# A change to a kernel

A Trainium2 kernel in raw Bass. Each change is traced through the code before it is run; then its result is given, and at the end why.

## The inputs

The reference program's inputs, by name, type and shape:

~~~text
x: float32 [8, 128, 128]
ctx_1024: float32 [8, 77, 128]
mask_1x1xSxS2_bk1: bool [1, 1, 128, 77]
L0_attn_ln_gamma: float32 [128]
L0_attn_ln_beta: float32 [128]
L0_attn_w_qkv: float32 [128, 384]
L0_attn_b_qkv: float32 [384]
L0_attn_w_out: float32 [128, 128]
L0_attn_b_out: float32 [128]
L0_xattn_Wq: float32 [128, 128]
L0_xattn_Wkv: float32 [128, 256]
L0_xattn_Wp: float32 [128, 128]
L0_xattn_bp: float32 [128]
L0_xattn_ln_g: float32 [8]
L0_xattn_ln_b: float32 [8]
L0_ffn_gate_w: float32 [8, 128]
L0_ffn_down_w: float32 [8, 64, 128]
L0_ffn_down_b: float32 [8, 64]
L0_ffn_up_w: float32 [8, 128, 64]
L0_ffn_up_b: float32 [8, 128]
L1_attn_ln_w: float32 [128]
L1_attn_ln_b: float32 [128]
L1_attn_r_w1: float32 [128, 64]
L1_attn_r_b1: float32 [64]
L1_attn_r_w2: float32 [64, 1]
L1_attn_r_b2: float32 [1]
L1_attn_Wq: float32 [128, 128]
L1_attn_bq: float32 [128]
L1_attn_Wk: float32 [128, 128]
L1_attn_bk: float32 [128]
L1_attn_Wv: float32 [128, 128]
L1_attn_bv: float32 [128]
L1_attn_Wo: float32 [128, 128]
L1_attn_bo: float32 [128]
L1_attn_in_w: float32 [128, 512]
L1_attn_conv_w: float32 [256, 4]
L1_attn_conv_b: float32 [256]
L1_attn_xproj_w: float32 [256, 40]
L1_attn_dt_w: float32 [8, 256]
L1_attn_dt_b: float32 [256]
L1_attn_A_log: float32 [256, 16]
L1_attn_Dp: float32 [256]
L1_attn_out_w: float32 [256, 128]
L1_xattn_W_q: float32 [128, 128]
L1_xattn_W_k: float32 [128, 128]
L1_xattn_W_v: float32 [128, 128]
L1_xattn_W_o: float32 [128, 128]
L1_ffn_gate_w: float32 [128, 8]
L1_ffn_Wg: float32 [8, 128, 256]
L1_ffn_Wu: float32 [8, 128, 256]
L1_ffn_Wd: float32 [8, 256, 128]
~~~

## The kernel

This version passes the check below. Parts that the changes do not touch are left out, as marked.

~~~python
from contextlib import ExitStack
import math
import numpy as np
import concourse.bass as bass
from concourse import mybir
F32 = mybir.dt.float32
BF16 = mybir.dt.bfloat16
U8 = mybir.dt.uint8
ALU = mybir.AluOpType
ACT = mybir.ActivationFunctionType
AX = mybir.AxisListType
B, T, D = 8, 128, 128
H, HD = 16, 8
G = 4
J = H // G
NU = B * G
NC = 77
VW = 32
HB = B // 2
E0, BN = 8, 64
KSEL = T // 4
TS = T - KSEL
DC, DS, DTR = 4, 16, 8
DIN = 2 * D
NH = DIN // 128
# ... lines 26 to 30 left out
class Ring:
    def __init__(self, banks, full, copied, jobs):
        self.banks, self.full, self.copied, self.jobs = banks, full, copied, jobs
        self.index = {name: n for n, name in enumerate(jobs)}
        self.filled = self.emptied = 0
    def fill(self, pe, name):
        n, size = self.filled, len(self.banks)
        assert self.jobs[n] == name, (self.jobs[n], name)
        if n >= size:
            pe.wait_ge(self.copied, n - size + 1)
        self.filled += 1
        return self.banks[n % size]
    def take(self, reader, name):
        n = self.emptied
        assert self.jobs[n] == name, (self.jobs[n], name)
        reader.wait_ge(self.full, n + 1)
        self.emptied += 1
        return self.banks[n % len(self.banks)]
    def wait_copied(self, eng, *names):
        eng.wait_ge(self.copied, max(self.index[n] for n in names) + 1)
    def drain(self, pe):
        if self.filled:
            pe.wait_ge(self.copied, self.filled)
# ... lines 54 to 62 left out
class Attention:
    def __init__(self, sem, name, nk, scale, kM, V, Wo, XB, Xout, masked=False):
        self.nk, self.scale, self.kM, self.V = nk, scale, kM, V
# ... lines 66 to 94 left out
ACT_JOBS = (["ctxT.0", "ctxT.1", "x0T.0", "x0T.1", "q1.0", "k1.0", "q1.1", "k1.1"]
            + ["x1T.0", "down3T", "up3T", "gate3T", "x1T.1", "k2.0", "k2.1", "q2T.0", "q2T.1"]
            + ["x2T.0"] + [f"hid.{t}.{c}" for c in range(2) for t in range(4)]
            + ["xnT.0", "xnT.1", "router.0", "router.1", "srow.0", "srow.1", "W5T", "xprojT", "Wdt.0", "Wdt.1", "k5.0", "k5.1", "v5.0", "v5.1", "xpT.0", "xpT.1"]
            + ["qa", "ka", "permT.0", "permT.1"] + [f"conv.{h}.{c}" for h in range(2) for c in range(2)]
            + [f"delta.{h}.{c}" for h in range(2) for c in range(2)] + [f"z.{h}.{c}" for h in range(2) for c in range(2)]
# ... lines 101 to 107 stand in the diff
        _build(nc, ctx, a, out)
def _build(nc, ctx, a, out):
    def sb(name, shape, dt=F32):
        return ctx.enter_context(nc.sbuf_tensor(name, shape, dt))
    def sem(name):
        return ctx.enter_context(nc.semaphore(name))
    PS = ctx.enter_context(nc.psum_tensor("PS", [128, 8, 512], F32))
    ident = sb("ident", [128, 128])
    identb = sb("identb", [128, 128], BF16)
    before = sb("before", [128, 128])
    after = sb("after", [128, 128])
    colnum = sb("colnum", [128, 128])
# ... lines 120 to 128 stand in the diff
    table_out = sb("table_out", [128, 8])
    gamma1 = sb("gamma1", [128, 1]); beta1 = sb("beta1", [128, 1])
    Wqkv1 = sb("Wqkv1", [128, 3 * D]); bqk1 = sb("bqk1", [128, 2]); bv1 = sb("bv1", [128, D])
    Wo1 = sb("Wo1", [128, D]); bo1 = sb("bo1", [128, D])
    Wq2 = sb("Wq2", [128, D]); Wkv2 = sb("Wkv2", [128, 2 * D]); Wp2 = sb("Wp2", [128, D]); bp2 = sb("bp2", [128, D])
# ... lines 134 to 152 left out
    inw4 = sb("inw4", [128, 2 * DIN]); convw = sb("convw", [128, DIN, DC]); convb = sb("convb", [128, NH])
    convin = sb("convin", [128, DC, DIN])
    xprojT = sb("xprojT", [DTR, NH, 128])
    Wdt = sb("Wdt", [128, NH, DIN])
    xproj = sb("xproj", [128, NH, DTR + 2 * DS]); dtw = sb("dtw", [DTR, DIN]); dtb = sb("dtb", [128, NH])
    Alog = sb("Alog", [128, NH, DS]); Aneg = sb("Aneg", [128, NH, DS]); Dp = sb("Dp", [128, NH])
    outw4 = sb("outw4", [128, NH, D])
    gate6 = sb("gate6", [128, E1])
    X = [sb(f"X{i}", [128, B, D]) for i in range(2)]
    XH = sb("XH", [128, B, D])
    XB = sb("XB", [128, B, D])
    xT = sb("xT", [128, B, T])
    ctxT = sb("ctxT", [128, B, NC])
    qT = sb("qT", [128, B, T])
    big = sb("big", [128, J * B * T + B * H * VW])
    kM1 = big[:, 0:J * B * T].rearrange("p (j b t) -> p j b t", j=J, b=B)
    V1 = big[:, J * B * T:].rearrange("p (b h w) -> p b h w", b=B, h=H)
    kM2 = sb("kM2", [128, J, B, NC]); V2full = sb("V2", [128, B * H * VW]); V2 = V2full[0:NC].rearrange("p (b h w) -> p b h w", b=B, h=H)
    kM5 = sb("kM5", [128, J, B, NC]); V5 = sb("V5", [NC, B, H, VW])
    mb1 = sb("mb1", [128, J]); sc2 = sb("sc2", [128, J]); sh2 = sb("sh2", [128, J]); mb4 = sb("mb4", [128, J])
    qc = sb("qc", [128, B, D]); sq = sb("sq", [128, B, D])
# ... lines 174 to 176 left out
    att = sb("att", [128, 2 * H * T])
    PT = att[:].rearrange("p (i g j t) -> p i g j t", i=2, g=G, j=J)
    mxp = sb("mxp", [128, 3, G, 32]); negsel = sb("negsel", [128, J, T], BF16); selc = sb("selc", [128, J])
# ... lines 180 to 188 left out
    dring = Ring([4, 5, 6, 7], sem("dve_bank_full"), sem("dve_bank_copied"), DVE_JOBS)
# ... lines 190 to 192 left out
    def event(name):
        if name not in ev:
            ev[name] = sem(name)
        return ev[name]
# ... lines 197 to 211 left out
    loads = {
# ... lines 213 to 236 left out
        "bc4": [(posbias[TS:T, :], row(a["L1_attn_bo"], KSEL))],
        "ssm": [(inw4[:], a["L1_attn_in_w"]),
                (convw[:], a["L1_attn_conv_w"].rearrange("(o n) c -> o n c", o=1).to_broadcast([128, DIN, DC])),
                (convb[:], a["L1_attn_conv_b"].rearrange("(h p) -> p h", p=128)),
                (xproj[:], a["L1_attn_xproj_w"].rearrange("(h p) n -> p h n", p=128)),
# ... lines 242 to 255 left out
    W768 = B * TS
    du = untransposed[:].rearrange("p (h n) -> p h n", h=NH)
    xc = V2full[:, 0:NH * W768].rearrange("p (h n) -> p h n", h=NH)
    zs = V2full[:, NH * W768:2 * NH * W768].rearrange("p (h n) -> p h n", h=NH)
    delta = big[:, 0:2 * W768].rearrange("p (h n) -> p h n", h=NH)
    def spare(t):
        return t[:].rearrange("p b d -> p (b d)")[:, 0:W768]
# ... lines 263 to 276 stand in the diff
    sp_relu = big[:, 8 * W768:10 * W768].rearrange("p (h n) -> p h n", h=NH)
    PADT = DC - 1 + T
    xpT = sb("xpT", [128, B, PADT])
    hrT = big[0:D // 2, 2 * B * T:3 * B * T].rearrange("p (b t) -> p b t", b=B)
    Srow = big[:, 0:B * T].rearrange("p (b t) -> p b t", b=B)
    scol = sb("scol", [128, B]); gt = big[:, B * T:2 * B * T].rearrange("p (b t) -> p b t", b=B); eq = V2full[:, 2 * NH * W768:2 * NH * W768 + B * T].rearrange("p (b t) -> p b t", b=B)
    rank = sb("rank", [128, B]); ties = sb("ties", [128, B]); sel = sb("sel", [128, B]); unsel = sb("unsel", [128, B]); cumU = sb("cumU", [128, B])
    pos = sb("pos", [128, B]); posa = sb("posa", [128, B])
    Perm = gt; PermT = eq
    qTa = ctxT[:].rearrange("p b t -> p (b t)")[:, 0:B * KSEL].rearrange("p (b k) -> p b k", b=B); kMa = att[:, 1536:1536 + J * B * KSEL].rearrange("p (j b k) -> p j b k", j=J, b=B); va = R[:, 0:2, :]
    Pa = convw[:].rearrange("p n c -> p (n c)").rearrange("p (n k) -> p n k", k=KSEL)
    PaT = XB[:].rearrange("p b d -> p (b d)").rearrange("p (n k) -> p n k", k=KSEL)
    mxa = sb("mxa", [128, 2 * H]); sma = sb("sma", [128, 2 * H])
# ... lines 290 to 299 stand in the diff
    g8 = sb("g8", [8, 8]); m8 = sb("m8", [8, 1]); c8 = sb("c8", [8, 8]); t64 = sb("t64", [8, 8, 8]); e64 = sb("e64", [8, 8, 8])
    r8 = sb("r8", [8, 8]); cT = sb("cT", [128, 8]); cexp = sb("cexp", [128, 4, B])
    aff = sb("aff", [128, B, E1]); am = sb("am", [128, B])
    hidE = [big[:, i * NI * B * T:(i + 1) * NI * B * T].rearrange("p (i n) -> p i n", i=NI) for i in range(2)]
    Wg6 = V2full[:, 0:E1 * IW].rearrange("p (e n) -> p e n", e=E1)
    Wu6 = V2full[:, E1 * IW:2 * E1 * IW].rearrange("p (e n) -> p e n", e=E1)
    Wd6 = big[:, 2 * NI * B * T:2 * NI * B * T + E1 * NI * D].rearrange("p (e n) -> p e n", e=E1 * NI)
    silu6 = [kM2flat[:, i * 512:(i + 1) * 512] for i in range(4)]
    block = ctx.enter_context(nc.Block())
    @block.sync
    def _(sp):
# ... lines 311 to 316 stand in the diff
        sp.dma_start(Wd6, a["L1_ffn_Wd"].rearrange("e (i p) d -> p (e i) d", p=128)).then_inc(experts_loaded, 16)
        for c in range(2):
            sp.wait_ge(event("out_ready"), c + 1)
            sp.dma_start(out.rearrange("b t d -> t b d")[:, c * HB:(c + 1) * HB, :],
                         X[0][:, c * HB:(c + 1) * HB, :]).then_inc(stored, 16)
        sp.wait_ge(stored, 32)
    @block.gpsimd
    def _(pool):
        P_ = nc.gpsimd
        def step(ins):
            pool.wait_ge(pool_step.sem, pool_step.then(ins))
        def affine(t, op, pattern, multiplier=1):
            return P_.affine_select(out=t, in_=t, compare_op=op, fill=1.0, base=0, pattern=pattern,
                                    channel_multiplier=multiplier)
        P_.memset(ident[:], 0.0)
        P_.memset(neg_half[:], -0.5)
        P_.memset(half_bh[:], -0.5)
        P_.memset(upb3[:], 0.0).then_inc(event("upb_zero"), 1)
        step(P_.memset(eps_col[:], EPS))
        affine(ident[:], ALU.not_equal, [[-1, 128]]).then_inc(const_ready, 1)
        pool.wait_ge(const_ready, 1)
# ... lines 338 to 344 stand in the diff
        affine(identb[:], ALU.not_equal, [[-1, 128]])
        affine(before[:], ALU.is_ge, [[1, 128]], -1)
        affine(after[:], ALU.is_ge, [[-1, 128]])
        affine(earlier[:], ALU.is_ge, [[-1, 8], [1, 8]], 0)
        def value_ones(*values):
            for v in values:
                ins = P_.memset(v[:, :, :, HD:VW], 0.0)
            step(ins)
            for v in values:
                ins = P_.memset(v[:, :, :, HD:HD + 1], 1.0)
            ins.then_inc(event("v_ones"), 1)
        powers = Count(ln_rstd)
        def rstds():
            for c in range(2):
                pool.wait_ge(ln_var, powers.n + 1)
                h = slice(c * HB, (c + 1) * HB)
                powers.then(P_.tensor_tensor(out=rstd[:, h], in0=ve[:, h], in1=neg_half[:], op=ALU.pow))
        def attention_pool(at, later=None):
            for b in range(B):
                pool.wait_ge(at.eps_ready, b + 1)
                P_.tensor_tensor(out=rstd[:, b:b + 1], in0=ve[:, b:b + 1], in1=neg_half[:, 0:1], op=ALU.pow)\
# ... lines 366 to 368 left out
        def wide(bias):
            return bias[:].rearrange("p (o n) -> p o n", o=1).to_broadcast([128, B, D])
        rstds()
        P_.iota(colnum[:], pattern=[[1, 128]], base=0, channel_multiplier=0, allow_small_or_imprecise_dtypes=True)
        P_.iota(slot_base[:], pattern=[[0, 1]], base=TS, channel_multiplier=1, allow_small_or_imprecise_dtypes=True)
        P_.memset(xpT[:, :, 0:DC - 1], 0.0)
# ... lines 375 to 382 stand in the diff
            dring.wait_copied(pool, "kv.3")
            P_.tensor_tensor(out=sq[0:NC], in0=qc[0:NC], in1=qc[0:NC], op=ALU.mult).then_inc(event("k_sq"), 1)
        k_parts = iter(K_PARTS)
        def key_rstds():
# ... lines 387 to 390 left out
            P_.tensor_tensor(out=hr1[0:NC, n], in0=hvar[0:NC, n], in1=half_bh[0:NC, 0:n.stop - n.start], op=ALU.pow)\
                .then_inc(event("k_rstd"), 1)
        def residual1():
            loaded(pool, "x0", "x1", "a1")
            step(P_.tensor_tensor(out=XB[:], in0=X[0][:], in1=X[0][:], op=ALU.add))
            P_.tensor_tensor(out=XB[:], in0=XB[:], in1=wide(bo1), op=ALU.add).then_inc(at1.xb_ready, 1)
        def residual2():
            loaded(pool, "l2")
            P_.tensor_tensor(out=XB[:], in0=X[1][:], in1=wide(bp2), op=ALU.add).then_inc(at2.xb_ready, 1)
# ... lines 400 to 405 left out
        pool.wait_ge(aring.full, aring.index["k2.1"] + 1)
        P_.tensor_tensor(out=sq[:, 0:HB], in0=qc[:, 0:HB], in1=qc[:, 0:HB], op=ALU.mult).then_inc(event("q_sq"), 1)
        pool.wait_ge(at1.x_ready, B)
        residual2()
# ... lines 410 to 418 stand in the diff
            pool.wait_ge(event("ve4_ready"), c + 1)
            P_.tensor_tensor(out=rstd4[:, h], in0=ve4[:, h], in1=neg_half[:], op=ALU.pow).then_inc(event("rstd4_ready"), 1)
        for c in range(2):
            h = slice(c * HB, (c + 1) * HB)
            P_.tensor_tensor(out=rstd[:, h], in0=ve[:, h], in1=neg_half[:], op=ALU.pow).then_inc(event("rstd3_ready"), 1)
        pool.wait_ge(event("equal_scores"), 1)
        P_.tensor_tensor(out=eq, in0=eq, in1=before[:].rearrange("p (o t) -> p o t", o=1).to_broadcast([128, B, T]),
# ... lines 426 to 429 left out
        P_.tensor_tensor(out=qGa, in0=qTa.rearrange("p (o b) k -> p o b k", o=1).to_broadcast([128, G, B, KSEL]),
                         in1=groupmask[:].rearrange("p (g o q) -> p g o q", o=1, q=1).to_broadcast([128, G, B, KSEL]),
                         op=ALU.mult).then_inc(event("qa_copies"), 1)
        aring.wait_copied(pool, "conv.1.1")
        for h in range(NH):
            P_.tensor_scalar(out=xD[:, h * W768:(h + 1) * W768], in0=xc[:, h, :], scalar1=Dp[:, h:h + 1], scalar2=None,
# ... lines 436 to 446 stand in the diff
        rstds()
    @block.scalar
    def _(act):
        A_ = nc.scalar.activation
        def step(ins):
            act.wait_ge(act_step.sem, act_step.then(ins))
        def copy_out(name, dst, view, func=ACT.Identity, **kw):
            A_(dst, view(aring.take(act, name)), func, **kw).then_inc(aring.copied, 1)
        def masked(name, dst, view, scale, shift):
            i = aring.take(act, name)
            for j in range(J):
                ins = A_(dst(j), view(i), ACT.Identity, scale=scale[:, j:j + 1],
                         **({"bias": shift[:, j:j + 1]} if shift is not None else {}))
            ins.then_inc(aring.copied, 1)
# ... lines 461 to 466 left out
        def attention_scalar(at, between):
            nk = at.nk
            for i in range(-2, B + 4):
                if 0 <= i - 1 < B:
# ... lines 471 to 473 left out
                    A_(outT[:], bank4(6), ACT.Copy).then_inc(at.outT_copied, 1)
                if -1 <= i < B + 2:
                    lo, hi = (0 if i + 1 < B else T), (2 * T if i >= 2 else T)
                    act.wait_ge(at.flipped_ready, i + 2)
                    A_(flipped[:, i % 2, lo:hi], PS[:, 7, lo:hi], ACT.Copy).then_inc(at.flipped_copied, 1)
                if 0 <= i < B:
                    if i >= 2:
                        act.wait_ge(at.pv_done, i - 1)
                    for g in range(G):
                        act.wait_ge(at.shifted_ready, G * i + g + 1)
                        A_(PT[0:nk, i % 2, g], bank4(at.bank(("exp", i), g), nk), ACT.Exp, scale=at.scale)\
# ... lines 485 to 488 left out
        def table(func):
            k = next(tables)
            A_(table_out[:, k:k + 1], eps_col[:], func)
# ... lines 492 to 517 left out
        A_(hr0[:], hss[:], ACT.Sqrt, scale=1.0 / HD, bias=eps_col[:]).then_inc(event("q_std"), 1)
# ... lines 519 to 524 left out
        A_(g8[:], g8[:], ACT.Exp).then_inc(event("gate3_exp"), 1)
# ... lines 526 to 535 left out
        copy_out("xprojT", xprojT[:], lambda i: PS[0:DTR, i, 0:NH * 128].rearrange("p (h n) -> p h n", h=NH))
        for h in range(NH):
            copy_out(f"Wdt.{h}", Wdt[:, h, :], lambda i: PS[:, i, 0:DIN])
# ... lines 539 to 543 left out
        for c in range(2):
            copy_out(f"xpT.{c}", xpT[:, c * HB:(c + 1) * HB, DC - 1:], bank4, scale=lnwb4[:, 0:1], bias=lnwb4[:, 1:2])
# ... lines 546 to 551 left out
        W384 = HB * TS
        def conv_silu(h, c):
            copy_out(f"conv.{h}.{c}", xc[:, h, c * W384:(c + 1) * W384], lambda i: PS[:, i, 0:W384], ACT.Silu,
# ... lines 555 to 557 left out
        A_(Pa, Pa, ACT.Exp, scale=1 / math.sqrt(HD)).then_inc(event("pa_exp"), 1)
        loaded(act, "ssm")
        A_(Aneg[:], Alog[:], ACT.Exp).then_inc(event("a_exp"), 1)
# ... lines 561 to 563 left out
        for h in range(NH):
            for c in range(2):
                i = aring.take(act, f"delta.{h}.{c}")
                w = slice(c * W384, (c + 1) * W384)
                A_(sp_abs[:, h, w], PS[:, i, 0:W384], ACT.Abs, bias=dtb[:, h:h + 1])
                A_(sp_relu[:, h, w], PS[:, i, 0:W384], ACT.Relu, bias=dtb[:, h:h + 1]).then_inc(aring.copied, 1)
            act.wait_ge(aring.copied, aring.emptied)
            A_(sp_exp[:, h, :], sp_abs[:, h, :], ACT.Exp, scale=-1.0).then_inc(event("sp_exp"), 1)
        for h in range(NH):
            act.wait_ge(event("sp_exp"), h + 1)
            A_(sp_log[:, h, :], sp_exp[:, h, :], ACT.Ln, bias=1.0).then_inc(event("sp_log"), 1)
        table(ACT.Exp)
        for h in range(NH):
            for c in range(2):
                copy_out(f"z.{h}.{c}", zs[:, h, c * W384:(c + 1) * W384], lambda i: PS[:, i, 0:W384], ACT.Copy)
        def decay(n):
            s, h = n // NH, n % NH
            if n < NH:
                act.wait_ge(event("delta_ready"), n + 1)
            if n >= NDA:
                act.wait_ge(event("h_ready"), n - NDA + 1)
# ... lines 585 to 602 stand in the diff
        for c in range(2):
            copy_out(f"q5.{c}", half(qT, c), bank4)
        attention_scalar(at5, {B: lambda: copy_out("x5T.0", half(xT, 0), bank4)})
        for k in range(E1 * NI * 2):
            if k == NI * 2:
                dring.wait_copied(act, "logits6")
                A_(aff[:], aff[:], ACT.Exp).then_inc(event("aff_exp"), 1)
# ... lines 610 to 612 left out
            A_(silu6[k % 4], PS[:, k % 2, :], ACT.Silu).then_inc(event("silu_ready"), 1)
    @block.vector
    def _(dve):
        V_ = nc.vector
        def step(ins):
            dve.wait_ge(dve_step.sem, dve_step.then(ins))
        def take(name):
            return dring.take(dve, name)
# ... lines 621 to 633 left out
        def norm_apply(src, dst, done, c):
            norm_apply.taken += 1
            dve.wait_ge(ln_rstd, norm_apply.taken)
            for b in range(c * HB, (c + 1) * HB):
                ins = V_.tensor_scalar(dst[:, b, :], src[:, b, :], mv[:, b, 0:1], rstd[:, b:b + 1],
                                       ALU.subtract, ALU.mult)
            ins.then_inc(event(done), 1)
        norm_apply.taken = 0
        def centre(W, k):
            w = W.rearrange("p (h d) -> p h d", h=H)
            step(V_.tensor_reduce(wmean[:, k, :], w, axis=AX.X, op=ALU.add))
            step(V_.tensor_scalar(wmean[:, k, :], wmean[:, k, :], 1.0 / HD, None, ALU.mult))
            return V_.tensor_tensor(w, w, wmean[:, k, :].rearrange("p (h o) -> p h o", o=1).to_broadcast([128, H, HD]),
                                    ALU.subtract)
        def head_sums(rows, squares, sums):
            dve.wait_ge(event(squares), 1)
            V_.tensor_reduce(hss[0:rows], sq[0:rows].rearrange("p b (h d) -> p (b h) d", d=HD), axis=AX.X,
# ... lines 651 to 659 left out
        def attention_vector(at, between):
            nk = at.nk
            def maximum(b, g):
# ... lines 663 to 665 left out
                V_.tensor_reduce(mxp[:, b % 3, g, 0:J],
                                 PS[:, at.bank(("max", b), g), 0:J * nk].rearrange("p (j k) -> p j k", j=J),
                                 axis=AX.X, op=ALU.max).then_inc(at.max_ready, 1)
            def remainder(b, k):
# ... lines 670 to 674 left out
                V_.tensor_tensor(mxp[:, b % 3, :, J * (k + 1):J * (k + 2)], whole, upper(mxp)[:, b % 3, :, J * k:J * (k + 1)],
                                 ALU.subtract).then_inc(at.part_ready, 1)
            o = PS[:, 6, :].rearrange("p (h w) -> p h w", h=H)
            for i in range(-2, B + 4):
# ... lines 679 to 719 left out
                if left:
                    dve.wait_ge(at.rstd_ready, b + 1)
                    V_.tensor_scalar(at.Xout[:, b, :], R[:, b, :], mv[:, b, 0:1], rstd[:, b:b + 1],
                                     ALU.subtract, ALU.mult).then_inc(at.x_ready, 1)
# ... lines 724 to 752 left out
        for p in range(4):
            kv = PS[0:NC, take(f"kv.{p}"), :].rearrange("p (b n) -> p b n", b=2)
            V_.tensor_copy(qc[0:NC, 2 * p:2 * p + 2, :], kv[:, :, 0:D])
            V_.tensor_copy(V2[:, 2 * p:2 * p + 2, :, 0:HD], kv[:, :, D:2 * D].rearrange("p b (h d) -> p b h d", h=H))\
                .then_inc(dring.copied, 1)
        for c in range(2):
            i = take(f"v1.{c}")
            V_.tensor_tensor(V1[:, c * HB:(c + 1) * HB, :, 0:HD],
                             bank4(i).rearrange("p b (h d) -> p b h d", h=H),
                             bv1[:].rearrange("p (o h d) -> p o h d", o=1, h=H).to_broadcast([128, HB, H, HD]),
                             ALU.add).then_inc(dring.copied, 1)
# ... lines 764 to 783 left out
        for c in range(2):
            V_.tensor_copy(half(qc, c), bank4(take(f"q2.{c}"))).then_inc(dring.copied, 1)
        dring.wait_copied(dve, "q2.1")
        dve.wait_ge(aring.full, aring.index["k2.1"] + 1)
# ... lines 788 to 797 left out
        for c in range(2):
            if c:
                V_.tensor_copy(half(xT, 1), bank4(take("x2T.1"))).then_inc(dring.copied, 1)
                dve.wait_ge(dring.copied, dring.emptied)
# ... lines 802 to 807 left out
        V_.tensor_scalar(g8[:], PS[0:8, i, 0:8], m8[:], 1.0 / T, ALU.subtract, ALU.mult).then_inc(dring.copied, 1)
# ... lines 809 to 825 left out
        V_.tensor_copy(cT[0:E0], PS[0:8, take("cT"), 0:8]).then_inc(dring.copied, 1)
        V_.tensor_copy(cexp[:], PS[:, take("cexp"), 0:4 * B].rearrange("p (t b) -> p t b", t=4)).then_inc(dring.copied, 1)
        dve.wait_ge(dring.copied, dring.emptied)
# ... lines 829 to 834 left out
        for c in range(2):
            h = slice(c * HB, (c + 1) * HB)
            V_.tensor_tensor(half(R, c), half(X[0], c), bank4(take(f"up.{c}")), ALU.add).then_inc(dring.copied, 1)
            dve.wait_ge(dring.copied, dring.emptied)
# ... lines 839 to 846 left out
        for c in range(2):
            dve.wait_ge(event("rstd4_ready"), c + 1)
            for b in range(c * HB, (c + 1) * HB):
                ins = V_.tensor_scalar(XH[:, b, :], R[:, b, :], mv[:, b, 0:1], rstd4[:, b:b + 1], ALU.subtract, ALU.mult)
            ins.then_inc(event("xh4"), 1)
        for c in range(2):
            dve.wait_ge(event("rstd3_ready"), c + 1)
            for b in range(c * HB, (c + 1) * HB):
                V_.tensor_scalar(X[1][:, b, :], R[:, b, :], mv[:, b, 0:1], rstd[:, b:b + 1], ALU.subtract, ALU.mult)
        aring.wait_copied(dve, "srow.1")
        V_.tensor_copy(scol[:], PS[:, take("scol"), 0:B]).then_inc(dring.copied, 1)
        dve.wait_ge(dring.copied, dring.emptied)
        V_.tensor_tensor(eq, Srow, wide(scol[:], [128, B, T]), ALU.is_equal).then_inc(event("equal_scores"), 1)
        step(V_.tensor_tensor(gt, Srow, wide(scol[:], [128, B, T]), ALU.is_gt))
        step(V_.tensor_reduce(rank[:], gt, axis=AX.X, op=ALU.add))
        dve.wait_ge(event("equal_earlier"), 1)
        step(V_.tensor_reduce(ties[:], eq, axis=AX.X, op=ALU.add))
# ... lines 864 to 866 left out
        i = take("cumU")
        V_.tensor_copy(cumU[:], PS[:, i, 0:B])
        V_.tensor_scalar(posa[:], PS[:, i, 0:B], -2.0, slot_base[:], ALU.mult, ALU.add).then_inc(dring.copied, 1)
        dve.wait_ge(dring.copied, dring.emptied)
        step(V_.tensor_tensor(posa[:], posa[:], sel[:], ALU.mult))
        step(V_.tensor_tensor(pos[:], cumU[:], posa[:], ALU.add))
        V_.tensor_tensor(Perm, colnum[:].rearrange("p (o t) -> p o t", o=1).to_broadcast([128, B, T]),
# ... lines 874 to 876 left out
        V_.tensor_tensor(va, PS[:, take("va"), 0:256].rearrange("p (b n) -> p b n", b=2),
                         bv4[:].rearrange("p (o n) -> p o n", o=1).to_broadcast([128, 2, D]), ALU.add)\
            .then_inc(dring.copied, 1)
        dve.wait_ge(event("sa_ready"), 1)
        Sa = PS[:, 4:8, 0:256].rearrange("p g (n k) -> p g n k", k=KSEL)
        step(V_.tensor_reduce(mxa[:].rearrange("p (g n) -> p g n", g=G), Sa, axis=AX.X, op=ALU.max))
        for g in range(G):
            ins = V_.tensor_tensor(Pa[:, 8 * g:8 * g + 8, :], Sa[:, g], wide(mxa[:, 8 * g:8 * g + 8], [128, 8, KSEL]),
                                   ALU.subtract)
        ins.then_inc(event("pa_shifted"), 1)
        dve.wait_ge(event("pa_exp"), 1)
        step(V_.tensor_reduce(sma[:], Pa, axis=AX.X, op=ALU.add))
        step(V_.reciprocal(sma[:], sma[:]))
# ... lines 890 to 904 stand in the diff
            dve.wait_ge(event("sp_exp"), h + 1)
            step(V_.tensor_scalar(sp_abs[:, h, :], sp_exp[:, h, :], 1.0, -1.0, ALU.add, ALU.add))
            step(V_.tensor_tensor(sp_abs[:, h, :], sp_exp[:, h, :], sp_abs[:, h, :], ALU.subtract))
            step(V_.tensor_tensor(sp_relu[:, h, :], sp_abs[:, h, :], sp_relu[:, h, :], ALU.add))
            if h == 0:
                dve.wait_ge(event("oa_ready"), 1)
                for n in range(2):
                    ins = V_.tensor_tensor(oa_heads[:, 16 * n:16 * n + 16, :].rearrange("p (c j) q -> p c j q", c=4),
                                           PS[:, 4:8, n * 128:(n + 1) * 128].rearrange("p c (j q) -> p c j q", j=J),
                                           headmask[:].rearrange("p (a j b) -> p a j b", a=1, b=1).to_broadcast([128, 4, J, KSEL]),
                                           ALU.mult)
                ins.then_inc(event("oa_masked"), 1)
# ... lines 917 to 921 left out
        for h in range(NH):
            dve.wait_ge(event("delta_ready"), h + 1)
            V_.tensor_tensor(du[:, h, :], delta[:, h, :], xc[:, h, :], ALU.mult).then_inc(event("du_ready"), 1)
        def scan(m):
            dve.wait_ge(event("dBu_ready"), m + 1)
            dve.wait_ge(event("dA_ready"), m + 1)
            if m >= NHS:
# ... lines 929 to 954 stand in the diff
            n = slice(512 * k, 512 * k + 512)
            dve.wait_ge(event("hC_used"), NH * (DS - 1) + (1 if k == 0 else NH))
            V_.tensor_tensor(xc_flat[:, n], PSflat[:, n], zs_flat[:, n], ALU.mult).then_inc(event("y_gated"), 1)
        loaded(dve, "bc4")
        for c in range(2):
            V_.tensor_tensor(dpos[TS:T, c * HB:(c + 1) * HB, :],
                             PS[TS:T, take(f"dposA.{c}"), :].rearrange("p (b n) -> p b n", b=HB),
                             posbias[TS:T, :].rearrange("p (o n) -> p o n", o=1).to_broadcast([KSEL, HB, D]),
                             ALU.add).then_inc(dring.copied, 1)
        for c in range(2):
            V_.tensor_copy(dpos[0:TS, c * HB:(c + 1) * HB, :],
                           PS[0:TS, take(f"dposS.{c}"), :].rearrange("p (b n) -> p b n", b=HB)).then_inc(dring.copied, 1)
        for c in range(2):
            i = take(f"dl.{c}")
            V_.scalar_tensor_tensor(half(R, c), half(X[1], c), 2.0, bank4(i), ALU.mult, ALU.add).then_inc(dring.copied, 1)
            dve.wait_ge(dring.copied, dring.emptied)
# ... lines 971 to 975 left out
        V_.tensor_copy(half(xT, 1), bank4(take("x5T.1"))).then_inc(dring.copied, 1)
        dve.wait_ge(at5.x_ready, B)
        for e in range(E1 + 1):
# ... lines 979 to 988 left out
            if e == 0:
                i = take("logits6")
                lg = PS[:, i, 0:B * E1].rearrange("p (b e) -> p b e", b=B)
                step(V_.tensor_reduce(am[:], lg, axis=AX.X, op=ALU.max))
                V_.tensor_tensor(aff[:], lg, wide(am[:], [128, B, E1]), ALU.subtract).then_inc(dring.copied, 1)
                dve.wait_ge(dring.copied, dring.emptied)
                dve.wait_ge(event("aff_exp"), 1)
                step(V_.tensor_reduce(am[:], aff[:], axis=AX.X, op=ALU.add))
# ... lines 997 to 1015 left out
    def _(pe):
        M_ = nc.tensor.matmul
        def fill(ring, name):
            return ring.fill(pe, name)
# ... lines 1020 to 1023 left out
        def transposes(name, srcs, rows, cols, ring=aring):
# ... lines 1025 to 1027 left out
            ins.then_inc(ring.full, 1)
        def product(ring, name, lhsT, rhs, rows=128, cols=512):
            i = fill(ring, name)
            M_(PS[0:rows, i, 0:cols], lhsT, rhs, start=True, stop=True).then_inc(ring.full, 1)
        def row_products(ring, name, lhsTs, rhs, rows=128, width=D):
# ... lines 1033 to 1035 left out
            ins.then_inc(ring.full, 1)
        def transposed_half(stage, c, X_, ready, per_half, ring=aring):
            pe.wait_ge(ready, per_half * (c + 1))
# ... lines 1039 to 1042 left out
        def attention_tensor(at, between):
            nk = at.nk
            aring.drain(pe)
            dring.drain(pe)
# ... lines 1047 to 1171 left out
        nc.tensor.transpose(PS[0:8, i, 0:8], c8[:], ident[0:8, 0:8]).then_inc(dring.full, 1)
# ... lines 1173 to 1176 left out
        ins.then_inc(dring.full, 1)
        hidden(1, (2, 3))
        for c in range(2):
# ... lines 1180 to 1187 left out
            ins.then_inc(dring.full, 1)
# ... lines 1189 to 1200 left out
        ins.then_inc(dring.full, 1)
# ... lines 1202 to 1205 left out
        for h in range(NH):
            ins = nc.tensor.transpose(PS[0:DTR, i, h * 128:(h + 1) * 128], xproj[:, h, 0:DTR], ident[:])
        ins.then_inc(aring.full, 1)
        aring.wait_copied(pe, "xprojT")
        for h in range(NH):
            product(aring, f"Wdt.{h}", xprojT[:, h, :], dtw[:], cols=DIN)
# ... lines 1212 to 1215 left out
        product(dring, "cumU", after[:], unsel[:], cols=B)
# ... lines 1217 to 1219 left out
        for c in range(2):
            i = fill(aring, f"xpT.{c}")
            for b4 in range(HB):
                ins = M_(PS[:, i, b4 * T:(b4 + 1) * T], XH[:, c * HB + b4, :], Perm[:, c * HB + b4, :], start=True, stop=True)
            ins.then_inc(aring.full, 1)
# ... lines 1225 to 1227 left out
        W384 = HB * TS
        chosen = xpT[:, :, DC - 1 + TS:]
        product(aring, "qa", Wqkvo4[:, 0, :], chosen, cols=B * KSEL)
        product(aring, "ka", Wqkvo4[:, 1, :], chosen, cols=B * KSEL)
        i = fill(dring, "va")
        for b in range(B):
            n, c = b // 4, b % 4
            ins = M_(PS[32 * c:32 * c + 32, i, n * D:(n + 1) * D], chosen[:, b, :], Wqkvo4[:, 2, :], start=True, stop=True)
        ins.then_inc(dring.full, 1)
        for c in range(2):
            transposes(f"permT.{c}", [Perm[:, b, :] for b in range(c * HB, (c + 1) * HB)], 128, 128)
        def conv(h, c):
            i = fill(aring, f"conv.{h}.{c}")
            for j in range(DC):
                ins = M_(PS[:, i, 0:W384], convin[:, j, 128 * h:128 * h + 128],
                         xpT[:, c * HB:(c + 1) * HB, j:j + TS], start=(j == 0), stop=(j == DC - 1))
            ins.then_inc(aring.full, 1)
        conv(0, 0)
        dring.drain(pe)
        aring.wait_copied(pe, "ka")
        pe.wait_ge(event("qa_copies"), 1)
        for g in range(G):
            for b in range(B):
                n, c = b // 4, b % 4
                ins = M_(PS[32 * c:32 * c + 32, 4 + g, n * 128:(n + 1) * 128].rearrange("p (j k) -> p j k", j=J),
                         qGa[:, g, b, :], kMa[:, :, b, :], start=True, stop=True)
        ins.then_inc(event("sa_ready"), 1)
        conv(0, 1)
        for c in range(2):
# ... lines 1257 to 1267 stand in the diff
                i = fill(aring, f"delta.{h}.{c}")
                for k in range(NH):
                    ins = M_(PS[:, i, 0:W384], Wdt[:, k, 128 * h:128 * h + 128], xc[:, k, c * W384:(c + 1) * W384],
                             start=(k == 0), stop=(k == NH - 1))
                ins.then_inc(aring.full, 1)
        pe.wait_ge(event("paT"), 1)
        dring.drain(pe)
        for n in range(2):
            for c in range(4):
                r = slice(32 * c, 32 * c + 32)
                for g in range(G):
                    ins = M_(PS[32 * g:32 * g + 32, 4 + c, n * 128:(n + 1) * 128].rearrange("p (j q) -> p j q", j=J),
                             va[r, n, 32 * g:32 * g + 32], PaT[r, 8 * g + 4 * n:8 * g + 4 * n + 4, :], start=True, stop=True)
        ins.then_inc(event("oa_ready"), 1)
        for h in range(NH):
            for c in range(2):
# ... lines 1284 to 1310 stand in the diff
                pe.wait_ge(event("last_hC_ready"), 1)
# ... lines 1312 to 1332 stand in the diff
            i = fill(dring, f"dposA.{c}")
            for b4 in range(HB):
                ins = M_(PS[TS:T, i, b4 * D:(b4 + 1) * D], oaT[:, c, 32 * b4:32 * b4 + 32], Wqkvo4[:, 3, :],
                         start=True, stop=True)
            ins.then_inc(dring.full, 1)
        pe.wait_ge(event("y_gated"), 3)
        for c in range(2):
            i = fill(dring, f"dposS.{c}")
            for b4 in range(HB):
                b = c * HB + b4
                for h in range(NH):
                    ins = M_(PS[0:TS, i, b4 * D:(b4 + 1) * D], xc[:, h, b * TS:(b + 1) * TS], outw4[:, h, :],
                             start=(h == 0), stop=(h == NH - 1))
            ins.then_inc(dring.full, 1)
        for c in range(2):
            dring.wait_copied(pe, f"dposS.{c}")
            i = fill(dring, f"dl.{c}")
            for b4 in range(HB):
                b = c * HB + b4
                ins = M_(PS[:, i, b4 * D:(b4 + 1) * D], PermT[:, b, :], dpos[:, b, :], start=True, stop=True)
            ins.then_inc(dring.full, 1)
        x_transposed("x4T", X[0], event("x4"), 1)
        for c in range(2):
            aring.wait_copied(pe, f"x4T.{c}")
            product(aring, f"q5.{c}", W5T[:, 0, :], half(xT, c))
        def gate_up(e, c):
            for i in range(NI):
# ... lines 1360 to 1362 left out
                M_(PS[:, n % 2, :], Wg6[:, e, i * 128:(i + 1) * 128], half(xT, c), start=True, stop=True)\
# ... lines 1364 to 1366 left out
                M_(PS[:, 2 + n % 2, :], Wu6[:, e, i * 128:(i + 1) * 128], half(xT, c), start=True, stop=True)\
                    .then_inc(event("up_ready"), 1)
        def first_expert():
            pe.wait_ge(experts_loaded, 3 * 16)
            aring.drain(pe)
            gate_up(0, 0)
        pe.wait_ge(event("v_ones"), 3)
        attention_tensor(at5, {B: lambda: transposed_half("x5T", 0, X[1], at5.x_ready, HB), B + 2: first_expert})
        loaded(pe, "g6")
        transposed_half("x5T", 1, X[1], at5.x_ready, HB, dring)
        dring.wait_copied(pe, "x5T.1")
        gate_up(0, 1)
        row_products(dring, "logits6", [xT[:, b, :] for b in range(B)], gate6[:], width=E1)
# ... lines 1380 to 1390 left out
        for e in range(1, E1):
            for c in range(2):
                gate_up(e, c)
            if e == 1:
                dring.drain(pe)
# ... lines 1396 to 1422 left out
~~~

## The check

Each version is built for the chip and then run in the instruction-level simulator with its race detector on. The run must end, and the outputs must be finite and agree with the reference within bounds. A version can fail by a data race, a semaphore race, a deadlock, NaN or inf, wrong values, a read of memory that it has not written, or a refusal by the build. The simulator fills memory that was never written with NaN and refuses most reads of bytes that still belong to an earlier tile.

## Change 1, to the kernel above

~~~diff
--- before.py
+++ after.py
@@ -101,7 +101,7 @@
             + ["x4T.0", "x4T.1", "q5.0", "q5.1", "x5T.0"])
 DVE_JOBS = (["kv.0", "kv.1", "kv.2", "kv.3", "v1.0", "v1.1", "q2.0", "q2.1"]
             + ["x2T.1", "logits8", "cT", "cexp", "up.0", "up.1", "scol"]
-            + ["cumU", "va", "BC.0", "BC.1", "dposA.0", "dposA.1", "dposS.0", "dposS.1", "dl.0", "dl.1", "x5T.1", "logits6"])
+            + ["cumU", "va", "BT", "C.0", "C.1", "dposA.0", "dposA.1", "dposS.0", "dposS.1", "dl.0", "dl.1", "x5T.1", "logits6"])
 def build(nc, a, out):
     ctx = ExitStack()
     with ctx:
@@ -120,9 +120,8 @@
     slot_base = sb("slot_base", [128, 1])
     groupmask = sb("groupmask", [128, G])
     headmask = sb("headmask", [128, J])
-    part_pick = sb("part_pick", [96, 32], BF16)
     spread8 = sb("spread8", [E0, E0 * BN])
-    xprojBC = sb("xprojBC", [128, NH, 3 * 2 * DS])
+    BT = sb("BT", [128, NH * B * TS // 256, DS])
     earlier = sb("earlier", [8, 8, 8])
     neg_half = sb("neg_half", [128, HB])
     eps_col = sb("eps_col", [128, 1])
@@ -263,14 +262,19 @@
     dA = [big[:, (2 + i) * W768:(3 + i) * W768] for i in range(2)] + [spare(X[0])]
     PSflat = PS[:].rearrange("p k n -> p (k n)")
     ypieces = [(0, 0, 512), (0, 512, 768), (1, 0, 256), (1, 256, 768)]
-    SPREAD = 3
-    dBu = [PSflat[:, 5 * 512 + i * W768:5 * 512 + (i + 1) * W768] for i in range(2)]
+    dBu = [PSflat[:, (4 + 2 * i) * 512:(4 + 2 * i) * 512 + W768] for i in range(2)]
+    NK = W768 // 128
+    duT = big[:, 4 * W768:6 * W768].rearrange("p (k d) -> p k d", k=NK)
+    qTflat = qT[:].rearrange("p b t -> p (b t)")
+    scaled = [[att[:, 1536 + 256 * k:1536 + 256 * (k + 1)] for k in range(NK)],
+              [qTflat[:, 256 * k:256 * (k + 1)] for k in range(4)] + [att[:, 3072 + 256 * k:3072 + 256 * (k + 1)] for k in range(2)]]
     hst = [big[:, (6 + i) * W768:(7 + i) * W768] for i in range(2)] + [spare(sq)]
     hC = [big[:, (8 + i) * W768:(9 + i) * W768] for i in range(2)] + [spare(XB), spare(ctxN)]
     NDA, NDB, NHS, NHC = len(dA), len(dBu), len(hst), len(hC)
     kM2flat = kM2[:].rearrange("p j b n -> p (j b n)")
     xD = kM2flat[:, 0:2 * W768]
-    Csb = [kM2flat[:, 2 * W768:3 * W768], spare(XH)]
+    Csb = [kM2flat[:, 2 * W768:3 * W768], spare(XH), spare(xT)]
+    NCS = len(Csb)
     sp_abs = big[:, 2 * W768:4 * W768].rearrange("p (h n) -> p h n", h=NH)
     sp_exp = big[:, 4 * W768:6 * W768].rearrange("p (h n) -> p h n", h=NH)
     sp_log = big[:, 6 * W768:8 * W768].rearrange("p (h n) -> p h n", h=NH)
@@ -290,10 +294,8 @@
     oaT = R[:, 4:6, :]
     oa_heads = Pa
     qGa = att[:, 3072:4096].rearrange("p (g b k) -> p g b k", g=G, b=B)
-    Ebflat = att[0:96, 0:1536]
-    sqb = sq[0:96].rearrange("p b d -> p (b d)").bitcast(BF16)
-    BC, BC3 = Ebflat[:, 0:W768], Ebflat[:, W768:].bitcast(BF16)[:, 0:W768]
-    BCh, BCm = sqb[:, 0:W768], sqb[:, W768:2 * W768]
+    Crows = att[0:DS, 0:W768]
+    Cdram = nc.dram_tensor("Cdram", [DS, W768], F32, kind="Internal").ap()
     dpos = qc
     hid = big[:, 0:4 * B * T].rearrange("p (t n) -> p t n", t=4)
     pooledT = sb("pooledT", [128, B])
@@ -311,6 +313,13 @@
         load(sp, "x0", "ln1", "a1")
         sp.wait_ge(event("upb_zero"), 1)
         load(sp, "l2", "l3", "l4", "l5", "ssm", "bc4", "g6")
+        dring.wait_copied(sp, "C.1")
+        sp.dma_start(Cdram, Crows).then_inc(event("c_stored"), 16)
+        sp.wait_ge(event("c_stored"), 16)
+        for s in range(DS):
+            if s >= NCS:
+                sp.wait_ge(event("hC_ready"), NH * (s - NCS + 1))
+            sp.dma_start(Csb[s % NCS], Cdram[s:s + 1, :].to_broadcast([128, W768])).then_inc(event("c_copied"), 16)
         sp.wait_ge(dring.full, dring.index["dl.1"] + 1)
         sp.dma_start(Wg6, a["L1_ffn_Wg"].rearrange("e d n -> d e n")).then_inc(experts_loaded, 16)
         sp.dma_start(Wu6, a["L1_ffn_Wu"].rearrange("e d n -> d e n")).then_inc(experts_loaded, 16)
@@ -338,7 +347,6 @@
         P_.memset(identb[:], 0.0)
         P_.memset(before[:], 0.0)
         P_.memset(after[:], 0.0)
-        P_.memset(part_pick[:], 0.0)
         P_.memset(earlier[:], 0.0)
         P_.memset(mxp[:], 0.0).then_inc(event("mxp_zero"), 1)
         step(P_.memset(spread8[:], 1.0))
@@ -375,8 +383,6 @@
         P_.memset(cT[:], 0.0)
         P_.tensor_tensor(out=spread8[:].rearrange("p (e c) -> p e c", e=E0), in0=spread8[:].rearrange("p (e c) -> p e c", e=E0),
                          in1=ident[0:E0, 0:E0].rearrange("p (e o) -> p e o", o=1).to_broadcast([E0, E0, BN]), op=ALU.mult)
-        for k in range(3):
-            step(affine(part_pick[32 * k:32 * k + 32, :], ALU.not_equal, [[-1, 32]]))
         value_ones(V1)
         value_ones(V2)
         def key_squares():
@@ -410,9 +416,7 @@
         attention_pool(at2)
         loaded(pool, "ssm")
         for j in range(DC):
-            P_.tensor_tensor(out=convin[:, j, :], in0=inw4[:, 0:DIN], in1=convw[:, :, j], op=ALU.mult)
-        for k in range(3):
-            ins = P_.tensor_copy(xprojBC[:, :, 2 * DS * k:2 * DS * (k + 1)], xproj[:, :, DTR:])
+            ins = P_.tensor_tensor(out=convin[:, j, :], in0=inw4[:, 0:DIN], in1=convw[:, :, j], op=ALU.mult)
         ins.then_inc(event("ssm_weights"), 1)
         for c in range(2):
             h = slice(c * HB, (c + 1) * HB)
@@ -436,11 +440,11 @@
                              op0=ALU.mult).then_inc(event("xD_ready"), 1)
         for n in range(NH * DS - 1):
             s = n // NH
-            pool.wait_ge(event("c_copied"), s + 1)
+            pool.wait_ge(event("c_copied"), 16 * (s + 1))
             pool.wait_ge(event("h_ready"), n + 1)
             if n >= NHC:
                 pool.wait_ge(event("hC_used"), n - NHC + 1)
-            P_.tensor_tensor(out=hC[n % NHC], in0=hst[n % NHS], in1=Csb[s % 2], op=ALU.mult)\
+            P_.tensor_tensor(out=hC[n % NHC], in0=hst[n % NHS], in1=Csb[s % NCS], op=ALU.mult)\
                 .then_inc(event("hC_ready"), 1)
         rstds()
         attention_pool(at5)
@@ -585,18 +589,31 @@
             A_(dA[n % NDA].rearrange("p (b t) -> p b t", b=B)[:, :, 1:TS],
                delta[:, h, :].rearrange("p (b t) -> p b t", b=B)[:, :, 1:TS],
                ACT.Exp, scale=Aneg[:, h, s:s + 1]).then_inc(event("dA_ready"), 1)
-        for h in range(NH):
-            decay(h)
+        def scale(s):
+            if s == 0:
+                dring.wait_copied(act, "BT")
+                act.wait_ge(event("duT0_copied"), 1)
+                act.wait_ge(event("duT1_copied"), 1)
+            if s >= 2:
+                act.wait_ge(event("dBu_ready"), NH * (s - 1))
+            for k in range(NK):
+                ins = A_(scaled[s % 2][k], duT[:, k, :], ACT.Identity, scale=BT[:, k, s:s + 1])
+            ins.then_inc(event("scaled"), 1)
+        decay(0)
+        act.wait_ge(event("duT_ready"), 1)
+        A_(duT[:, :, 0:128], PSflat[:, 4 * 512:4 * 512 + W768].rearrange("p (k d) -> p k d", k=NK), ACT.Identity)\
+            .then_inc(event("duT0_copied"), 1)
+        decay(1)
+        scale(0)
+        decay(2)
+        scale(1)
         for s in range(DS):
-            if s + 1 < DS:
-                decay(NH * (s + 1))
-            act.wait_ge(event("c_ready"), s + 1)
-            if s >= 2:
-                act.wait_ge(event("hC_ready"), NH * (s - 1))
-            A_(Csb[s % 2].rearrange("p (c n) -> p c n", c=2), PS[:, SPREAD:SPREAD + 2, 0:W384], ACT.Copy)\
-                .then_inc(event("c_copied"), 1)
-            if s + 1 < DS:
-                decay(NH * (s + 1) + 1)
+            if NH * s + 3 < NH * DS:
+                decay(NH * s + 3)
+            if s + 2 < DS:
+                scale(s + 2)
+            if NH * s + 4 < NH * DS:
+                decay(NH * s + 4)
         A_(zs[:], zs[:], ACT.Silu).then_inc(event("z_ready"), 1)
         for c in range(2):
             copy_out(f"x4T.{c}", half(xT, c), bank4)
@@ -890,15 +907,9 @@
         step(V_.tensor_tensor(Pa, Pa, wide(sma[:], [128, 2 * H, KSEL]), ALU.mult))
         V_.transpose(PaT.rearrange("p n k -> p (n k)"), Pa.rearrange("p n k -> p (n k)")).then_inc(event("paT"), 1)
         W384 = HB * TS
-        for c in range(2):
-            V_.tensor_copy(BC[:, c * W384:(c + 1) * W384], PS[0:96, take(f"BC.{c}"), 0:W384]).then_inc(dring.copied, 1)
-        dve.wait_ge(dring.copied, dring.emptied)
-        step(V_.tensor_copy(BCh, BC))
-        V_.tensor_copy(BC3[0:32], BCh[0:32])
-        step(V_.tensor_tensor(BC, BC, BCh, ALU.subtract))
-        step(V_.tensor_copy(BCm, BC))
-        V_.tensor_copy(BC3[32:64], BCm[32:64])
-        V_.tensor_tensor(BC3[64:96], BC[64:96], BCm[64:96], ALU.subtract).then_inc(event("bc_parts"), 1)
+        V_.tensor_copy(BT[:].rearrange("p k s -> p (k s)"), PS[:, take("BT"), 0:NK * DS]).then_inc(dring.copied, 1)
+        for c in range(2):
+            V_.tensor_copy(Crows[:, c * W384:(c + 1) * W384], PS[0:DS, take(f"C.{c}"), 0:W384]).then_inc(dring.copied, 1)
         dve.wait_ge(event("a_exp"), 1)
         V_.tensor_scalar(Aneg[:], Aneg[:], -1.0, None, ALU.mult)
         for h in range(NH):
@@ -929,26 +940,21 @@
                 dve.wait_ge(event("hC_ready"), m - NHS + 1)
             V_.tensor_tensor_scan(hst[m % NHS], dA[m % NDA], dBu[m % NDB], 0.0, ALU.mult, ALU.add)\
                 .then_inc(event("h_ready"), 1)
-        for s in range(DS):
-            dve.wait_ge(event("b_ready"), s + 1)
-            for h in range(NH):
-                n = NH * s + h
-                if s == 0:
-                    dve.wait_ge(event("du_ready"), h + 1)
-                if n >= NDB:
-                    dve.wait_ge(event("h_ready"), n - NDB + 1)
-                V_.tensor_tensor(dBu[n % NDB].rearrange("p (c n) -> p c n", c=2),
-                                 du[:, h, :].rearrange("p (c n) -> p c n", c=2),
-                                 PS[:, SPREAD:SPREAD + 2, 0:W384], ALU.mult).then_inc(event("dBu_ready"), 1)
-            for h in range(NH):
-                scan(NH * s + h)
+        dve.wait_ge(event("duT_ready"), 2)
+        V_.tensor_copy(duT[:, :, 128:256], PSflat[:, 6 * 512:6 * 512 + W768].rearrange("p (k d) -> p k d", k=NK))\
+            .then_inc(event("duT1_copied"), 1)
+        for n in range(NH * DS):
+            scan(n)
+            if n == 8:
+                dve.wait_ge(event("oa_masked"), 1)
+                V_.tensor_reduce(oaT.rearrange("p n (c q) -> p (n c) q", c=4),
+                                 oa_heads.rearrange("p (b j) q -> p b q j", j=J), axis=AX.X,
+                                 op=ALU.add).then_inc(event("oaT_ready"), 1)
         n = NH * DS - 1
-        dve.wait_ge(event("c_copied"), DS)
+        dve.wait_ge(event("c_copied"), 16 * DS)
         dve.wait_ge(event("h_ready"), n + 1)
         dve.wait_ge(event("hC_used"), n - NHC + 1)
-        V_.tensor_tensor(hC[n % NHC], hst[n % NHS], Csb[(DS - 1) % 2], ALU.mult).then_inc(event("last_hC_ready"), 1)
-        V_.tensor_reduce(oaT.rearrange("p n (c q) -> p (n c) q", c=4), oa_heads.rearrange("p (b j) q -> p b q j", j=J),
-                         axis=AX.X, op=ALU.add).then_inc(event("oaT_ready"), 1)
+        V_.tensor_tensor(hC[n % NHC], hst[n % NHS], Csb[(DS - 1) % NCS], ALU.mult).then_inc(event("last_hC_ready"), 1)
         dve.wait_ge(event("z_ready"), 1)
         xc_flat, zs_flat = (t.rearrange("p h n -> p (h n)") for t in (xc, zs))
         for k in range(3):
@@ -1257,11 +1263,17 @@
             conv(1, c)
         aring.wait_copied(pe, "conv.1.1")
         pe.wait_ge(event("pa_shifted"), 1)
+        i = fill(dring, "BT")
+        for k in range(NK):
+            for h in range(NH):
+                ins = M_(PS[:, i, k * DS:(k + 1) * DS], xc[:, h, k * 128:(k + 1) * 128], xproj[:, h, DTR:DTR + DS],
+                         start=(h == 0), stop=(h == NH - 1))
+        ins.then_inc(dring.full, 1)
         for c in range(2):
             w = slice(c * W384, (c + 1) * W384)
-            i = fill(dring, f"BC.{c}")
+            i = fill(dring, f"C.{c}")
             for h in range(NH):
-                ins = M_(PS[0:96, i, 0:W384], xprojBC[:, h, :], xc[:, h, w], start=(h == 0), stop=(h == NH - 1))
+                ins = M_(PS[0:DS, i, 0:W384], xproj[:, h, DTR + DS:], xc[:, h, w], start=(h == 0), stop=(h == NH - 1))
             ins.then_inc(dring.full, 1)
         for h in range(NH):
             for c in range(2):
@@ -1284,27 +1296,23 @@
                 product(aring, f"z.{h}.{c}", inw4[:, DIN + 128 * h:DIN + 128 * h + 128],
                         xpT[:, c * HB:(c + 1) * HB, DC - 1:DC - 1 + TS], cols=W384)
         pe.wait_ge(event("oa_masked"), 1)
-        pe.wait_ge(event("bc_parts"), 1)
         def y_piece(h, lo, hi):
             return PSflat[:, h * W768 + lo:h * W768 + hi]
         def y_start():
             pe.wait_ge(event("xD_ready"), NH)
             for k in range(3):
                 M_(PS[:, k, :], ident[:], xD[:, k * 512:(k + 1) * 512], start=True, stop=False)
-        def spread_B(s):
-            if s:
-                pe.wait_ge(event("c_copied"), s)
-            spread(DS * 0 + s, "b_ready")
-        def spread_C(s):
-            pe.wait_ge(event("dBu_ready"), NH * (s + 1))
-            spread(DS * 1 + s, "c_ready")
-        def spread(r, ready):
-            for c in range(2):
-                ins = M_(PS[:, SPREAD + c, 0:W384], part_pick[:, r:r + 1].to_broadcast([96, 128]),
-                         BC3[:, c * W384:(c + 1) * W384], start=True, stop=True)
-            ins.then_inc(event(ready), 1)
-        def accumulate(s, h):
-            n = NH * s + h
+        def inputs(n):
+            s, h = n // NH, n % NH
+            pe.wait_ge(event("scaled"), s + 1)
+            if n >= NDB:
+                pe.wait_ge(event("h_ready"), n - NDB + 1)
+            for k in range(NK):
+                ins = nc.tensor.transpose(dBu[n % NDB][:, 128 * k:128 * (k + 1)],
+                                          scaled[s % 2][k][:, 128 * h:128 * (h + 1)], ident[:])
+            ins.then_inc(event("dBu_ready"), 1)
+        def accumulate(n):
+            h = n % NH
             if n < NH * DS - 1:
                 pe.wait_ge(event("hC_ready"), n + 1)
             else:
@@ -1312,21 +1320,26 @@
             for k, lo, hi in ypieces:
                 if k == h:
                     ins = M_(y_piece(h, lo, hi), ident[:], hC[n % NHC][:, lo:hi], start=False,
-                             stop=(s == DS - 1 and (h, lo) != (0, 512)))
+                             stop=(n // NH == DS - 1 and (h, lo) != (0, 512)))
             ins.then_inc(event("hC_used"), 1)
         aring.drain(pe)
-        for s in range(DS):
-            spread_B(s)
-            if s == 0:
-                y_start()
-            else:
-                accumulate(s - 1, 0)
-            spread_C(s)
-            if s:
-                accumulate(s - 1, 1)
+        dring.drain(pe)
         for h in range(NH):
-            accumulate(DS - 1, h)
-        pe.wait_ge(event("c_copied"), DS)
+            pe.wait_ge(event("du_ready"), h + 1)
+            for k in range(NK):
+                ins = nc.tensor.transpose(PSflat[:, (4 + 2 * h) * 512 + 128 * k:(4 + 2 * h) * 512 + 128 * (k + 1)],
+                                          du[:, h, 128 * k:128 * (k + 1)], ident[:])
+            ins.then_inc(event("duT_ready"), 1)
+        y_start()
+        pe.wait_ge(event("duT0_copied"), 1)
+        inputs(0)
+        pe.wait_ge(event("duT1_copied"), 1)
+        for n in range(1, NH * DS):
+            inputs(n)
+            if n >= 3:
+                accumulate(n - 3)
+        for n in range(NH * DS - 3, NH * DS):
+            accumulate(n)
         pe.wait_ge(event("h_ready"), NH * DS)
         pe.wait_ge(event("oaT_ready"), 1)
         for c in range(2):
~~~

### Trace

1. The diff, hunk by hunk.
 - DVE_JOBS: "BC.0","BC.1" become "BT","C.0","C.1" on ring banks 4..7, shifting later bank numbers by one.
 - part_pick and xprojBC go; BT [128, 12, 16] comes.
 - dBu moves to banks 4-5 and 6-7; duT lies in big 4..6 W768 (W768 = 8·96 = 768); scaled lies in att and qT; Csb gains spare(xT), so NCS = 3.
 - Crows is att[0:16, 0:768]; Cdram is an internal DRAM tensor.
 - sync: one store, then 16 broadcast loads on c_stored and c_copied.
 - gpsimd: part_pick and xprojBC work removed; c_copied counted in 16s.
 - scalar: scale(), the duT0 copy and a new decay order.
 - vector: BT and C copies, the duT1 copy, scans, the oaT reduce moved to n == 8.
 - tensor: BT and C matmuls, du transposes, inputs(n), accumulate(n).

2. Shapes. BT's third dim: NH·B·TS//256 = 2·8·96/256 = 6, so BT is [128, 6, 16], correcting step 1; NK = 768/128 = 6. The copy takes 96 PSUM columns into 6·16 = 96. duT is 1536/6 = 256 wide per k. Columns 128h..128h+127 hold half h. The shapes agree.

3. Ring numbering. DVE_JOBS indices: kv 0-3, v1 4-5, q2 6-7, x2T.1 8, logits8 9, cT 10, cexp 11, up 12-13, scol 14, cumU 15, va 16, BT 17, C.0 18, C.1 19. Banks are 4 + n%4: va 4, BT 5, C.0 6, C.1 7. Do BT, C.0, C.1 overwrite Sa in banks 4..7 before it is read? The PE waits `pa_shifted` before the fills; that increment is on the last Pa subtract, after mxa, so Sa has been read. The vector engine's older subtracts finish in queue order. Then oa matmuls write banks 4..7 after `dring.drain(pe)`, which now includes BT and C. Closed.
 After C.1, dposA.0 has index 20, bank 4; dposA.1 5; dposS 6, 7; dl 4, 5; x5T.1 6; logits6 7. Bank 6 is also used by attention's `o`, but x5T.1 comes after attention_tensor in PE order; the later vector wait `at5.x_ready, B` follows the x5T.1 take. The attention's last reads of bank 6 precede x_ready B, which x5T.1 waits (per_half·2 = 8). In the old order x5T.1 had index 24, bank 5... counted: old va 16, BC 17-18, dposA 19-20, dposS 21-22, dl 23-24, x5T.1 25 → bank 5, logits6 26 → bank 6. Now bank 6 and bank 7. first_expert and gate_up(0, 1) use banks 0..3, so bank 6/7 are not theirs. Bank 7 holds `flipped`, whose last copy for i = B+1 precedes the last PV. What runs on banks 4-7 from the e loop is in left-out lines; the printed "if e == 1: dring.drain(pe)" guards ring banks before that use; e = 0 down products are hidden.

4. PSUM during the scan. y covers banks 0-2 (1536 columns). dBu 0 covers bank 4 and half of 5; dBu 1 bank 6 and half of 7. Transposes of 128 columns: bank 4 columns 0,128,256,384, then bank 5 0,128; none crosses a bank. Each transpose is fp32 to fp32 PSUM. The scan's inputs are dA (SBUF) and dBu (PSUM): one PSUM operand. Legal.

5. oa_masked against duT. du transposes write banks 4..7; oa was in banks 4..7. The PE waits `oa_masked, 1` before, so the read is over. The aring's banks (z, delta) are drained by `aring.drain(pe)` before y_start. Closed.

6. duT in big 4..6 W768 shares bytes with sp_exp. sp_exp's last readers: the scalar's Ln (sp_log) and the vector's sp_abs subtract. duT0 copy runs on scalar after `duT_ready` 1, which waits `du_ready` 1, after delta h = 0. Could sp_exp h = 1 still be read? `pe.wait_ge(event("du_ready"), h+1)` for h = 0 only gives delta_ready... The copy writes duT[:, :, 0:128], spread over all of 4..6 W768, including sp_exp[:, 1]. The scalar's own Ln for h = 1 is earlier in its queue, and the z copies follow. The vector's sp_exp reads for h = 1 (in the loop before lines 917-921) precede du on the vector queue: the steps for each h wait completion, and du h = 0 comes after all. So du_ready 1 implies both. The Ln on scalar: h = 1 Ln is waited by the vector for delta_ready 2, but du h = 0 needs delta_ready 1 only in semaphore value; the delta instructions lie in 917-921. The Ln reading sp_exp is many activations earlier in the scalar queue; this same-engine write after read is ordered if the vector's wait on that Ln comes before du h = 0, which `duT_ready` 1 follows.

7. hst at 6..8 W768 shares with sp_log; hC at 8..10 with sp_relu; unchanged places. dA[0], dA[1] at 2..4 W768 share sp_abs; unchanged.

8. scaled. Slot 0: att 1536..3071; slot 1: qTflat 0..1023 and att 3072..3583. att 1536.. held kMa (B·KSEL·J = 1024 → 1536..2559) and qGa 3072..4095, read by Sa matmuls, done before sa_ready. Scalar reaches scale(0) after BT copied, after pa_shifted, after sa_ready. qT is next written at `q5`, and read earlier by attention 2; q5 copies wait x4T matmuls far later. Old Ebflat used att[0:96, 0:1536]; Crows lies in 0:768. Is another att user live? at5's PT begins after attention_tensor. qT held layer-2 queries; kMa etc. done. Closed. Does at5's PT write overlap scaled reads? All transposes finish before the last scans. Closed.

9. Scale slots. scale(s) waits dBu_ready ≥ 2(s−1): inputs through n = 2(s−1)−1 = 2(s−2)+1, the last of s−2. Right. BT read is after `wait_copied(act, "BT")`.

10. Deadlock test. scalar: decay(0) needs delta_ready 1; duT0 copy; decay(1); scale(0) needs duT1_copied, on vector after duT_ready 2. decay(2): n = 2 < NDA = 3. scale(1). Loop s = 0: decay(3) waits h_ready 1; scan(0) needs dBu 1: inputs(0) needs scaled 1 and duT0_copied. scale(2) waits dBu_ready 2: inputs(1) needs scaled 1. decay(4) waits h_ready 2. s = 1: decay(5), h_ready 3: scan 2 needs dBu 3: inputs(2) needs scaled 2, h_ready 1. Fine. scale(3) waits dBu_ready 4, inputs(3) needs h_ready 2; then accumulate(0) needs hC_ready 1: pool needs c_copied 16. Last: s = 15: decay(33) and (34) skipped; s = 14: decay(31), n = 32 skipped. All 32 covered.

11. PE order: inputs(0) writes banks 4-5, where du half 0 was; waits duT0_copied. inputs(1) writes 6-7 after duT1_copied. Scan(8) then the oaT reduce waits oa_masked, own queue. oa_masked increments once. oaT is R[:, 4:6]; R's other content is va at 0:2. oa_heads is Pa = convw. Does oaT have another reader earlier? No; dposA waits `oaT_ready`. Closed.

12. hC. Pool covers n 0..30; vector n = 31, waits hC_used ≥ 31−4+1 = 28: accumulate(27) follows inputs(30), which waits h_ready 29. accumulate(27) needs hC_ready 28. Then inputs(31) waits h_ready 30. No cycle. h_ready is waited by the vector itself as a step; c_copied 256.

13. The C loads. The 16 loads all increment c_copied by 16. Pool waits `16 * (s + 1)`. Up to three DMAs are in flight: loads 0, 1, 2 issue without waiting on each other, and s ≥ 3 waits hC_ready 2(s−2). Does "c_copied ≥ 16" mean load 0 has landed? The Trainium skill, on why a DMA increments by 16, says that two DMAs in flight sharing one semaphore let the wait pass before the first has landed, as the next one's early engine completions fill the count. Here Cdram[s:s+1] broadcast to 128 partitions; each load is 128 descriptors of 3072 bytes. At s = 0 loads 0, 1, 2 are all in flight and pool waits 16, an intermediate value that increments of load 1 can help meet. Is a wait between loads present? `if s >= NCS` only; none on c_copied. Load 3 issues after hC_ready 2, which needs 16, while loads 1, 2 may be in flight. So the wait for 16 can be met by different increments.
 Does the passing code do this kind of thing? `experts_loaded` has three DMAs and one wait at 3·16, the total; `stored` waits 32, the total. c_copied waits partial totals, so it differs in kind.

14. Other hazards on the loads. spare(xT) written by load 2 while xT's last reader must be done: the router matmuls precede C.1. XH's reader is the xpT matmul; done earlier. kM2flat 2·768..2304: sized 4·8·77 = 2464, fits; xD takes 0..1535. Does load s reuse the slot safely? Slot s%3 was read by the hC of s−3: hC_ready 2(s−2), right. Csb for 15 is read by vector, no later load.
 Crows store: waits C.1 copied (index+1 = 20), covering both C copies. Cdram read waits c_stored 16, the full count of a lone DMA. x4T writing xT waits x4, after y, after all reads.
 The matmul rhs `xproj[:, h, DTR:DTR + DS]` and `xproj[:, h, DTR + DS:]` are [128, 16], loaded with "ssm"; earlier transposes on PE use xproj after a load wait presumably in left-out lines. 

15. Weighing. Banks, slot reuse and deadlock close above. What remains is step 13: partial waits on one semaphore shared by overlapping DMAs, with nothing ordering load 0 before load 1. This is met on the first pool multiplication, whichever schedule, for a detector of waits that different increments can meet; a data race on Csb is the second face of it. The forecast is a semaphore race, with the queue's in-order completion as the only thing that could excuse it, which the Trainium skill denies.

Verdict before the run: it fails with a semaphore race (chance of passing: 20 in 100).

### Result

The version failed with a semaphore race.

~~~text
SemaphoreRace: Pool (I-270) waits for semaphore $187 c_copied >= 16, which can be met by SP (I-103) (incremented it to 16) and also by SP (I-105) (incremented it to 48): on hardware the wait may pass after either.
~~~

## Trying a fix

Step 13 found this fault. Pool (I-270) waits for `c_copied` >= 16, which load 0 (I-103, to 16) should meet, but I-105, an overlapping load, can meet it too. The repair must order each load's increments after those of the loads before it; one wait does so without another semaphore.

~~~diff
--- before.py
+++ after.py
@@ -318,4 +318,6 @@
         sp.wait_ge(event("c_stored"), 16)
         for s in range(DS):
+            if s:
+                sp.wait_ge(event("c_copied"), 16 * s)
             if s >= NCS:
                 sp.wait_ge(event("hC_ready"), NH * (s - NCS + 1))
~~~

Load s is issued only after `c_copied` has reached 16·s, so its increments follow all those that Pool's wait for 16·s counts. The vector wait for 256 is the full total. No deadlock is added: load 0 needs only `c_stored`, and the slot waits are unchanged. Three slots stay, so loads still run ahead of the products. The main risk is a second fault, in the reused bytes or in left-out lines, that the first one hid. Chance of passing: 77 in 100.

The patched version passed the check.

The pass confirms that the shared count was the fault, not how a chip behaves, where the patched version was not run. The patch cures it but adds more order than needed: no two of the 16 loads can be in flight at once. The first cause's "must order each load's increments after those of the loads before it" is too strong: one semaphore for each `Csb` slot, on the loads and both readers' waits, would also do.

## Why change 1 failed

The deciding rule is in the Trainium skill's DMA page: two DMAs in flight on one semaphore can let a wait for a partial count pass early, with stale data seen on trn2. The fault therefore matters on a chip too: Pool could multiply by an unlanded `Csb`. In the passing kernel `c_copied` came from one scalar copy per s, ordered by `c_ready`.

The trace in hindsight. The forecast was right. Step 13 decided it. Two slips were corrected on the page: step 1's "BT [128, 12, 16]" is [128, 6, 16], and step 3's "index 24" for the old `x5T.1` is 25. Three more went uncorrected. Step 2 calls the 6 in the shape of `BT` its third dim, but it is the second. Step 14 calls both `xproj` slices the matmul rhs, but `xproj[:, h, DTR + DS:]` is the lhsT of the C matmul; its [128, 16] shape stands. Step 3's claim that the last `flipped` copy, at i = B + 1, precedes the last PV is most likely backwards, since the scalar loop issues it after the last `outT` copy, at i = B; the reuse of bank 7 likely rests instead on the PE's wait for `x_ready`, through left-out lines. Steps 3, 6 and 14 leaned on left-out lines: the expert loop, the delta instructions, and the waits for `xproj` and the readers of `xT`. The patched version's pass settles, for the simulator, the doubts on banks, `duT` reuse and deadlock; it does not settle them for the chip. Step 15's second face, a data race on `Csb`, was reported by neither run.

To carry over. When one compute copy per step is replaced by DMAs issued ahead into rotating slots, check each wait on a partial count. Every increment that the wait does not count must be ordered after the wait itself or after the increments that it counts. One semaphore for each slot in flight gives this where a slot is loaded again only after its readers, and so does issuing each later DMA only after the earlier counts have arrived.
